# A change to a kernel

A Trainium2 kernel in raw Bass. Each change is traced through the code before it is run; then its result is given, and at the end why.

## The inputs

From the reference program:

~~~python
kernel_name = 'mk_decoder_preln_d1_seqx_r8_6795c0'
~~~

The reference program's inputs, by name, type and shape:

~~~text
x: float32 [128, 64, 128]
ctx_1024: float32 [128, 64, 128]
mask_BxS2_if1: int32 [128, 64]
L0_attn_Wq: float32 [128, 128]
L0_attn_Wk: float32 [128, 128]
L0_attn_Wv: float32 [128, 128]
L0_attn_Wo: float32 [128, 128]
L0_ffn_ln_scale: float32 [128]
L0_ffn_ln_bias: float32 [128]
L0_ffn_gate_w: float32 [8, 128]
L0_ffn_Wg: float32 [8, 128, 256]
L0_ffn_Wu: float32 [8, 128, 256]
L0_ffn_Wd: float32 [8, 256, 128]
L0_ffn_sWg: float32 [128, 256]
L0_ffn_sWu: float32 [128, 256]
L0_ffn_sWd: float32 [256, 128]
~~~

## The kernel

This version passes the check below. Parts that the changes do not touch are left out, as marked.

~~~python
import numpy as np
import concourse.bass as bass
from concourse import mybir
from contextlib import ExitStack
F32 = mybir.dt.float32
BF16 = mybir.dt.bfloat16
I32 = mybir.dt.int32
ALU = mybir.AluOpType
ACT = mybir.ActivationFunctionType
AX = mybir.AxisListType.X
P = 128
SEQS, T, D = 128, 64, 128
TOKENS = SEQS * T
H, DH = 16, 8
HALF = DH // 2
TILES = TOKENS // P
GT = 4
GROUPS = TILES // GT
GS = GT * P // T
GN = GT * P
R, C = 8, 2
# ... lines 22 to 24 left out
E, INTER, TOP = 8, 256, 2
CH = INTER // P
LN_EPS, DEN_EPS, TOP_EPS = 1e-5, 1e-6, 1e-5
SCALE = DH ** -0.5
MASKED = -1e9 / SCALE
REGION = TOKENS + P
TILE_MAX = (TOP * TOKENS + E * (P - 1)) // P
# ... lines 32 to 44 stand in the diff
CONST_AT = dict(zip(CONST, np.cumsum([0, *CONST.values()])[:-1].tolist()))
CONST_N = sum(CONST.values())
def shape_constants():
# ... lines 48 to 51 left out
    part("ident")[:] = np.eye(P)
# ... lines 53 to 67 left out
def on(g):
    return not isinstance(g, int) or 0 <= g < GROUPS
def since(g, first):
    return not isinstance(g, int) or g >= first
def decoder_block(nc, x, ctx, mask, wq, wk, wv, wo, ln_scale, ln_bias, gate_w, wg, wu, wd, swg, swu, swd,
# ... lines 73 to 75 left out
    with ExitStack() as stack:
        def sb(name, shape, dt=F32):
            return stack.enter_context(nc.sbuf_tensor(name, shape, dt))
        banks = [stack.enter_context(nc.psum_tensor(f"bank{n}", [P, 512], F32)) for n in range(8)]
        A_S, A_O, FRONT0, B_S, B_T, B_O, FRONT1 = 0, 1, 2, (3, 4), 5, 6, 7
        F_UP, F_HT, F_X, F_O = (0, 1, 2), (3, 4, 5), 6, 7
        X = sb("X", [P, TILES, D])
        xfT = sb("xfT", [P, TOKENS])
        con = sb("con", [P, CONST_N])
# ... lines 85 to 91 stand in the diff
        ones_row = sb("ones_row", [1, P], BF16)
# ... lines 93 to 98 stand in the diff
            const(n) for n in ("ident", "causal", "cos", "sin", "row", "half", "order"))
        a_stat = sb("a_stat", [P, GT, 6])
        a_mv = sb("a_mv", [P, GT, 2])
        a_rs = sb("a_rs", [P, GT])
        a_xn = sb("a_xn", [P, GT, D])
        a_xnT = sb("a_xnT", [P, GN])
        qk = sb("qk", [P, GT * 2 * D])
        rot = sb("rot", [P, GT * 2 * D])
        phi = sb("phi", [P, GT * 2 * D])
# ... lines 108 to 125 left out
        bias_row = sb("bias_row", [1, 2, GN], BF16)
# ... lines 127 to 132 left out
        b_rec = sb("b_rec", [P, 2, R * C])
        b_y = sb("b_y", [P, 2, D])
# ... lines 135 to 142 stand in the diff
        c_p = sb("c_p", [P, GT, E])
        c_t = sb("c_t", [P, GT, E])
        c_pick = sb("c_pick", [P, TOP, GT, E])
        c_sel = sb("c_sel", [P, GT, E], BF16)
        c_m = sb("c_m", [P, GT])
        c_best = sb("c_best", [P, TOP, GT])
        c_pos = sb("c_pos", [P, GT, E])
        c_hit = sb("c_hit", [P, TOP, GT, E])
        c_at = sb("c_at", [P, GT, TOP])
        c_idx = sb("c_idx", [P, 2, GT, TOP], I32)
# ... lines 153 to 159 stand in the diff
        t_sq = sb("t_sq", [1, E, E])
        t_end = sb("t_end", [1, E])
# ... lines 162 to 169 left out
        s_sg = phi[:, :].rearrange("p (c n) -> p c n", c=CH)
        s_h = Vblk[:, :, :, :, :, :].rearrange("p m b r c e -> p (m b r c e)")[:, 0:2 * CH * GN]\
            .rearrange("p (m c n) -> p m c n", m=2, c=CH)
        f_x = sb("f_x", [P, UNROLL, ROW])
        f_xT = sb("f_xT", [P, 3, P])
        f_sg, f_h, f_hT = (room[:, n * 3 * INTER:(n + 1) * 3 * INTER].rearrange("p (m i) -> p m i", i=INTER)
                           for room, n in ((qk[:, :], 0), (rot[:, :], 0), (Am[:, :, :].rearrange("p m n -> p (m n)"), 0)))
        f_y = sb("f_y", [P, UNROLL, D])
# ... lines 178 to 192 stand in the diff
        f_in = [S[f"f_in{u}"] for u in range(UNROLL)]
        f_out = [S[f"f_out{u}"] for u in range(UNROLL)]
# ... lines 195 to 200 left out
        mixed_v = mixed.rearrange("(o t p) d -> o p t d", o=TOP, p=P)
# ... lines 202 to 224 left out
        def routed_slots(eng, slot):
            for u in range(UNROLL):
                slot(0, u)
# ... lines 228 to 240 stand in the diff
            for n, w in enumerate((wq, wk, wv, wo)):
                sp.dma_start(a_xn[:, n, :], w).then_inc(S["w_in"], 16)
# ... lines 243 to 247 left out
            def load_ctx(j):
# ... lines 249 to 252 left out
                sp.dma_start(maskB[:, :], mask[bass.ds(j * GS, GS), :].rearrange("b k -> (b k)")
                             .rearrange("(o n) -> o n", o=1).to_broadcast([P, GN])).then_inc(S["b_in"], 16)
# ... lines 255 to 258 left out
            sp.wait_ge(S["set_z"], 1)
# ... lines 260 to 278 left out
            for e in range(E):
                at = sp.value_load(t_pad[0:1, e:e + 1], min_val=e * REGION, max_val=e * REGION + TOKENS)
                sp.dma_start(routed[bass.ds(at, P), :], pad[:, :]).then_inc(S["t_padded"], 16)
            sp.wait_ge(S["t_padded"], 16 * E)
            sp.wait_ge(S["t_spare"], 16)
            for m in range(2):
                sp.wait_ge(c_sc[m], 16 * GT * TOP * (GROUPS // 2))
            def load_tile(t, u):
                at = sp.value_load(t_row[0:1, bass.ds(t * UNROLL + u, 1)], min_val=0,
# ... lines 288 to 290 left out
                sp.dma_start(f_x[:, u, :], routed[bass.ds(at, P), :]).then_inc(f_in[u], 16)
# ... lines 292 to 296 left out
            for u in range(UNROLL):
                sp.wait_ge(f_out[u], 16 * TURNS)
# ... lines 299 to 310 left out
        def _(pe):
            pe.wait_ge(S["con_in"], 16)
            pe.wait_ge(S["w_in"], 7 * 16)
            for n in range(4):
                pe.transpose(banks[0][:, n * D:(n + 1) * D], a_xn[:, n, :], ident)
# ... lines 316 to 324 stand in the diff
                if on(d):
                    pe.wait_ge(S["c_lg"], d + 1)
                elif since(f, 1):
                    pe.wait_ge(S["a_kcd"], C * f)
                for t in range(GT):
                    ins = pe.transpose(banks[FRONT0][:, t * P:(t + 1) * P], a_xn[:, t, :], ident)
                ins.then_inc(S["a_xnT_ps"], 1)
            def a_project(f, h):
# ... lines 333 to 336 left out
                pe.wait_ge(S["a_xnTd"], f + 1)
                for m, bank in enumerate((FRONT1, FRONT0)):
# ... lines 339 to 342 left out
                    ins.then_inc(S["a_qk_ps"], 1)
            def a_project_v(f):
                pe.wait_ge(S["a_qkd"], 2 * f + 1)
# ... lines 346 to 350 left out
                ins.then_inc(S["a_v_ps"], 1)
            def a_qk_T(f, h, c):
                pe.wait_ge(S["a_ph"], f + 1)
                if on(h):
                    pe.wait_ge(S["a_x1"], h + 1)
                else:
                    pe.wait_ge(S["a_vd"], C * f + C)
# ... lines 358 to 361 left out
                if on(c):
                    pe.wait_ge(S["c_xfTd"], 2 * c + 2)
# ... lines 364 to 376 left out
            def a_values(a, k, par):
# ... lines 378 to 380 left out
                elif k == 0:
                    pe.wait_ge(S["a_vd"], C * a + C)
# ... lines 383 to 385 left out
                for r in range(R):
                    at = t % 2 * H * E9 + r * C * E9
# ... lines 388 to 390 left out
            def a_out_T(h, f, d):
                pe.wait_ge(S["a_yd"], GT * h + GT)
                if on(f):
                    pe.wait_ge(S["a_qkd"], 2 * f + 2)
                elif on(d):
                    pe.wait_ge(S["c_lg"], d + 1)
# ... lines 397 to 399 left out
            def a_out(h, f):
                if on(f):
                    pe.wait_ge(S["a_vd"], C * f + C)
# ... lines 403 to 445 left out
            def b_values(b, k, par):
# ... lines 447 to 454 left out
                for rp in range(R // 2):
                    for c in range(C):
                        at = t % 2 * H * E9 + (rp * C + c) * 2 * E9
# ... lines 458 to 461 left out
            def c_norm_T(c, h, d, par):
                pe.wait_ge(S["c_xf"], GT * c + GT)
                if on(d):
                    pe.wait_ge(S["c_read"], d + 1)
# ... lines 466 to 469 left out
                ins.then_inc(S["c_xfT_ps"], 1)
            def c_logits(c, f):
                if on(f):
                    pe.wait_ge(S["a_kcd"], C * f + C)
                pe.wait_ge(S["c_xfTd"], 2 * c + 2)
# ... lines 475 to 477 left out
                ins.then_inc(S["c_lg_ps"], 1)
            def c_positions(d, h):
                pe.wait_ge(S["c_seld"], d + 1)
# ... lines 481 to 493 left out
                ins.then_inc(S["c_ps"], 1)
            def step(s, par):
                f, a, h, b, c, d = s + 1, s, s - 1, s - 2, s - 3, s - BEHIND
                odd = 1 - par
# ... lines 498 to 534 left out
            pe.wait_ge(S["c_xfTd"], 2 * GROUPS)
            pe.wait_ge(S["c_read"], GROUPS)
# ... lines 537 to 558 left out
            def tile_T(t, u):
                n = t * UNROLL + u
                pe.wait_ge(f_in[u], 16 * t + 16)
                if not is_first(t, u):
                    pe.wait_ge(S["f_xTd"], n)
                pe.transpose(banks[F_X][:, 0:P], f_x[:, u, 0:D], ident).then_inc(S["f_xT_ps"], 1)
            def tile_up(t, u):
# ... lines 566 to 579 stand in the diff
                e = pe.value_load(t_expert[0:1, bass.ds(n, 1)], min_val=0, max_val=E - 1)
                pe.wait_ge(S["f_hTd"], n + 1)
# ... lines 582 to 600 stand in the diff
            act.wait_ge(S["set_ps"], 1)
# ... lines 602 to 608 stand in the diff
            def a_norm_evac(f):
                act.wait_ge(S["a_xnT_ps"], f + 1)
                act.copy(a_xnT[:, :], banks[FRONT0][:, :]).then_inc(S["a_xnTd"], 1)
            def a_qk_evac(f):
                if since(f, 1):
                    act.wait_ge(S["a_ph"], f)
                for m, bank in enumerate((FRONT1, FRONT0)):
                    act.wait_ge(S["a_qk_ps"], 2 * f + m + 1)
                    act.copy(qk[:, m * GN:(m + 1) * GN], banks[bank][:, :]).then_inc(S["a_qkd"], 1)
            def a_v_evac(f, par):
                if since(f, 2):
                    act.wait_ge(S["a_av"], GS * (f - 1))
                act.wait_ge(S["a_v_ps"], f + 1)
                for c in range(C):
                    rows = slice(c * T, (c + 1) * T)
                    act.copy(Vblk[rows, par, :, :, c, 0:DH],
# ... lines 625 to 632 stand in the diff
                    act.wait_ge(S["a_qb"], GS * (f - 1))
                    act.wait_ge(S["a_s"], GS * (f - 1))
                act.copy(qT[:, par, :], banks[FRONT1][:, :]).then_inc(S["a_qTd"], 1)
                act.wait_ge(S["a_kT_ps"], f + 1)
                for c in range(C):
                    act.copy(Kc[c * T:(c + 1) * T, par, :, c, :], halves_of(FRONT0, c)).then_inc(S["a_kcd"], 1)
            def a_out_evac(h):
                act.wait_ge(S["a_yT_ps"], h + 1)
                act.copy(a_yT[:, :], banks[FRONT0][:, :]).then_inc(S["a_yTd"], 1)
            def b_norm_evac(h, par):
# ... lines 643 to 645 left out
                for c in range(C):
                    act.copy(Qc[c * T:(c + 1) * T, par, :, c, :], halves_of(FRONT1, c)).then_inc(S["b_qcd"], 1)
# ... lines 648 to 654 left out
            def b_probs_evac(b, k):
                act.wait_ge(S["b_eT_ps"], GS * b + k + 1)
                act.copy(ExT[:, k % 2].rearrange("p r c q -> p (r c q)"), banks[B_T][:, :]).then_inc(S["b_eTd"], 1)
            def c_norm_evac(c, par):
                act.wait_ge(S["c_xfT_ps"], c + 1)
                if since(c, 1):
                    act.wait_ge(S["c_lg_ps"], c)
                act.copy(c_xfT[:, :], banks[FRONT0][:, :]).then_inc(S["c_xfTd"], 1)
                act.copy(xfT[:, bass.ds(c * GN, GN)], banks[FRONT0][:, :]).then_inc(S["c_xfTd"], 1)
                act.copy(c_row[:, par, :, 1, 0:D], c_row[:, par, :, 0, 0:D]).then_inc(S["c_cp"], 1)
            def c_exp(c):
                act.wait_ge(S["c_lg"], c + 1)
                act.activation(c_p[:, :, :], c_p[:, :, :], ACT.Exp).then_inc(S["c_ex"], 1)
            def step(s, par):
                f, a, h, b, c, d = s + 1, s, s - 1, s - 2, s - 3, s - BEHIND
                odd = 1 - par
# ... lines 671 to 695 left out
            def shared(i):
                for c in range(CH):
                    act.wait_ge(S["s_up"], i * CH + c + 1)
                    if since(i, 1):
                        act.wait_ge(S["s_hd"], (i - 1) * CH + c + 1)
                    act.activation(s_sg[:, c, :], banks[2 * c][:, :], ACT.Silu).then_inc(S["s_si"], 1)
            shared(0)
# ... lines 703 to 722 stand in the diff
                act.dma_start(tok_out[:, group(i), :], X[:, group(i), :]).then_inc(S["y_st"], 16)
        @block.gpsimd
        def _(pool):
            pool.memset(pad[:, :], 0.0).then_inc(S["set_z"], 1)
            pool.memset(rot[:, 0:P], 1.0).then_inc(S["set_z"], 1)
            pool.memset(Kc[:, :, :, :, :], 0.0).then_inc(S["set_z"], 1)
            pool.memset(Qc[:, :, :, :, :], 0.0).then_inc(S["set_z"], 1)
# ... lines 730 to 735 stand in the diff
            pool.wait_ge(S["con_in"], 16)
            for m in range(2):
# ... lines 738 to 743 left out
            ins.then_inc(S["set_z"], 1)
            def carry_wait(u):
                return pool.tensor_tensor(tick[:, u:u + 1], minus_half[:, 0:1], minus_half[:, 0:1], ALU.add)
            rows = row.rearrange("p (r o) -> p r o", o=1).to_broadcast([P, R, T])
# ... lines 748 to 753 stand in the diff
            def a_block(g, k, par):
                if k == 0:
                    pool.wait_ge(S["a_qTd"], g + 1)
                if since(g, 1) or k >= RING:
# ... lines 758 to 765 left out
            def a_rope(f):
                pool.wait_ge(S["a_qkd"], 2 * f + 2)
# ... lines 768 to 771 left out
                for half in range(2):
                    pool.tensor_tensor(dst[:, :, half, :], src[:, :, 1 - half, :],
                                       sin.rearrange("p (o f) -> p o f", o=1).to_broadcast([P, GT * 2 * H, HALF]),
                                       ALU.mult).then_inc(S["a_r2"], 1)
            def b_context(h, par, c):
                pool.wait_ge(S["b_in"], B_LOADS * 16 * (h + 1))
                if since(h, 2):
                    pool.wait_ge(S["b_av"], GS * (h - 1))
                src = ctxD[:, :, :].rearrange("p b (c r q e) -> p c q b r e", c=C, q=2, e=DH)
                for q in range(2):
                        mark = halves[:, q:q + 1].rearrange("p (a b o) -> p a b o", a=1, o=1)
                        pool.tensor_tensor(Cblk[:, par, :, :, c, q, 0:DH], src[:, c, q],
                                           mark.to_broadcast([P, GS, R // 2, DH]), ALU.mult).then_inc(S["b_cb"], 1)
            def c_scatter(d, par, t):
# ... lines 786 to 792 stand in the diff
                        .then_inc(c_sc[par], 16)
            def step(s, par):
                e, f, a, h, b, c, d = s + 2, s + 1, s, s - 1, s - 2, s - 3, s - BEHIND
                odd = 1 - par
                for k in range(GS):
                    if k == 3 and on(c):
                        rsqrt(c, c_rs, S["c_ve"], S["c_rsd"])
                    if k == 6 and on(h):
# ... lines 801 to 807 stand in the diff
                        a_block(g, n, odd if n < 2 else par)
                    g, n = slot_of(b, k + 2)
                    if on(g):
                        b_block(g, n, odd if n < 2 else par)
                    if k < C and on(h):
                        b_context(h, odd, k)
                    if k == 2 and on(f):
                        a_rope(f)
                    if k >= 5 and on(d):
                        c_scatter(d, par, k - 5)
# ... lines 818 to 835 stand in the diff
            dve.wait_ge(S["set_z"], 1)
            dve.memset(pad[:, D + 1:D + 2].bitcast(I32), NOWHERE).then_inc(S["set_d"], 1)
            dve.wait_ge(S["con_in"], 16)
            dve.tensor_copy(before[:, :], const("before")).then_inc(S["set_d"], 1)
            dve.tensor_copy(c_base[:, :], const("region")).then_inc(S["set_d"], 1)
            dve.tensor_copy(c_place[:, :, :].rearrange("p t n -> p (t n)"), const("place")).then_inc(S["set_d"], 1)
            dve.wait_ge(S["w_in"], 7 * 16)
            dve.wait_ge(S["set_ps"], 1)
            dve.tensor_scalar(gateT[:, :], banks[1][:, 0:E], lnp[:, 0:1], None, ALU.mult).then_inc(S["set_d"], 1)
            dve.tensor_scalar(rot[:, P:P + E], banks[1][:, 0:E], lnp[:, 1:2], None, ALU.mult).then_inc(S["set_d"], 1)
            dve.wait_ge(S["set_cp"], 3)
            def statistics(i, src, stat, mv, rs, s_st, s_ag, s_ve):
                for t in range(GT):
                    dve.bn_stats(stat[:, t, :], src(t)).then_inc(s_st, 1)
                dve.wait_ge(s_st, GT * i + GT)
                dve.memset(rs[:, :], LN_EPS)
                for t in range(GT):
                    dve.bn_aggr(mv[:, t, :], stat[:, t, :]).then_inc(s_ag, 1)
                dve.wait_ge(s_ag, GT * i + GT)
                dve.tensor_tensor(rs[:, :], rs[:, :], mv[:, :, 1], ALU.add).then_inc(s_ve, 1)
# ... lines 856 to 862 left out
            def a_statistics(f):
                dve.wait_ge(S["x_in0" if isinstance(f, int) and f == 0 else "x_in1"], 16)
                statistics(f, x_tile(f), a_stat, a_mv, a_rs, S["a_st"], S["a_ag"], S["a_ve"])
            def a_norm(f):
                if since(f, 1):
                    dve.wait_ge(S["a_xnT_ps"], f)
                normalise(f, x_tile(f), a_mv, a_rs, lambda t: a_xn[:, t, :], S["a_rsd"], S["a_xnd"])
            def a_rotate(f):
                dve.wait_ge(S["a_qkd"], 2 * f + 2)
                n = GT * 2 * H * 2
                dve.tensor_tensor(rot[:, :].rearrange("p (n f) -> p n f", f=HALF),
                                  qk[:, :].rearrange("p (n f) -> p n f", f=HALF),
                                  cos.rearrange("p (o f) -> p o f", o=1).to_broadcast([P, n, HALF]), ALU.mult)\
                    .then_inc(S["a_r1"], 1)
            def a_rotate2(f):
                dve.wait_ge(S["a_r1"], f + 1)
                dve.wait_ge(S["a_r2"], 2 * f + 2)
                for half, op in ((0, ALU.subtract), (1, ALU.add)):
# ... lines 881 to 891 stand in the diff
                                  banks[A_S][:, :].rearrange("p (r n) -> p r n", n=T),
                                  causal.rearrange("p (o n) -> p o n", o=1).to_broadcast([P, R, T]), ALU.mult)\
                    .then_inc(S["a_am"], 1)
            def a_divide(g, m):
# ... lines 896 to 899 left out
                dve.reciprocal(a_rec[:, :, :], a_den[:, :, :]).then_inc(S["a_rc"], 1)
# ... lines 901 to 903 left out
                for t in range(2):
# ... lines 905 to 907 left out
                    dve.tensor_tensor(dst, src, rec, ALU.mult).then_inc(S["a_yd"], 1)
# ... lines 909 to 928 left out
            def b_max(b, k):
# ... lines 930 to 933 left out
                dve.tensor_scalar(shift[:, k, :], mx[:, k, :], -SCALE, None, ALU.mult).then_inc(S["b_mh"], 1)
            def b_divide(g, m):
                dve.wait_ge(S["b_av"], GS * g + (m + 1) * (GS // 2))
                num = banks[B_O][:, 0:2 * H * E9].rearrange("p (t n e) -> p t n e", t=2, e=E9)
                dve.reciprocal(b_rec[:, :, :], num[:, :, :, DH]).then_inc(S["b_rc"], 1)
# ... lines 939 to 949 left out
                dve.tensor_tensor(xs, xs, b_y[:, :, :], ALU.add).then_inc(S["b_x2"], 1)
                if m == 1:
                    dve.wait_ge(S["b_x2"], 2 * g + 2)
            def c_statistics(c):
                statistics(c, x_tile(c), c_stat, c_mv, c_rs, S["c_st"], S["c_ag"], S["c_ve"])
            def c_norm(c, par):
# ... lines 956 to 1007 stand in the diff
                dve.tensor_tensor(c_pos[:, :, :], bank[:, 0:GT * E].rearrange("p (t e) -> p t e", e=E),
                                  per_expert(c_base[:, :]), ALU.add).then_inc(S["c_posd"], 1)
                dve.wait_ge(S["c_posd"], d + 1)
                dve.tensor_tensor(c_base[:, :], c_base[:, :], bank[:, GT * E:(GT + 1) * E], ALU.add).then_inc(S["c_read"], 1)
                dve.tensor_tensor(c_hit[:, :, :, :], c_pick[:, :, :, :],
                                  c_pos[:, :, :].rearrange("p (o t) e -> p o t e", o=1).to_broadcast([P, TOP, GT, E]),
                                  ALU.mult).then_inc(S["c_hitd"], 1)
                dve.wait_ge(S["c_hitd"], d + 1)
                dve.tensor_reduce(c_at[:, :, :].rearrange("p t n -> p n t"), c_hit[:, :, :, :], AX, ALU.add)\
                    .then_inc(S["c_atd"], 1)
                dve.wait_ge(S["c_atd"], d + 1)
                dve.tensor_copy(c_idx[:, par, :, :], c_at[:, :, :]).then_inc(S["c_idxd"], 1)
            def step(s, par):
                e, f, a, h, b, c, d = s + 2, s + 1, s, s - 1, s - 2, s - 3, s - BEHIND
                odd = 1 - par
                for k in range(GS):
# ... lines 1024 to 1033 left out
                    if k % 4 == 1:
                        g, m = (b, 0) if k == 5 else (b - 1, 1)
                        if on(g):
# ... lines 1037 to 1042 stand in the diff
                        c_statistics(c)
                    if k == 3 and on(d):
                        c_index(d, par)
                    if k == 3 and on(f):
                        a_rotate2(f)
                    if k == 3 and on(c):
                        c_norm(c, odd)
# ... lines 1050 to 1052 left out
                        b_statistics(h)
                    if k == 6 and on(h):
# ... lines 1055 to 1066 stand in the diff
                links[0] += 1
                ins.then_inc(S["t_ch"], 1)
                dve.wait_ge(S["t_ch"], links[0])
            dve.wait_ge(S["c_read"], GROUPS)
# ... lines 1071 to 1089 left out
            dve.tensor_scalar(t_expert[:, :], t_e[:, :], float(E - 1), None, ALU.min).then_inc(S["t_done"], 1)
            def shared_up(i, par):
                for c in range(CH):
                    dve.wait_ge(S["s_si"], i * CH + c + 1)
                    dve.tensor_tensor(s_h[:, par, c, :], s_sg[:, c, :], banks[2 * c + 1][:, :], ALU.mult)\
                        .then_inc(S["s_hd"], 1)
            def shared_add(i, par):
                dve.wait_ge(S["s_dn"], i + 1)
                xs = X[:, group(i), :]
                dve.tensor_tensor(xs, xs, banks[4 + par][:, :].rearrange("p (t d) -> p t d", t=GT), ALU.add)\
                    .then_inc(S["s_ac"], 1)
# ... lines 1101 to 1116 stand in the diff
                dve.wait_ge(y_ld[u], 32 * (i // Y_RING + 1))
                xs = X[:, group(i), :].rearrange("p t d -> p (t d)")
                dve.tensor_tensor(xs, xs, y_in[:, u * GN:(u + 1) * GN], ALU.add).then_inc(S["y_ad"], 1)
                dve.wait_ge(S["y_ad"], i + 1)
                dve.tensor_tensor(xs, xs, y_in2[:, u * GN:(u + 1) * GN], ALU.add).then_inc(S["y_sum"], 1)
# ... lines 1122 to 1142 left out
~~~

## The check

Each version is built for the chip and then run in the instruction-level simulator with its race detector on. The run must end, and the outputs must be finite and agree with the reference within bounds. A version can fail by a data race, a semaphore race, a deadlock, NaN or inf, wrong values, a read of memory that it has not written, or a refusal by the build. The simulator fills memory that was never written with NaN and refuses most reads of bytes that still belong to an earlier tile. The race detector takes semaphore waits and drains, with what follows from them, as order. Queue order serves between TensorE's matmuls and transposes, except in the row-tile case below; on another engine it does not order a compute instruction's write after an earlier compute instruction's read, whatever the distance. It also counts as data races, when nothing orders them, two engines on one PSUM bank and 32-partition quadrant, reads included; two matmuls from different row tiles of one tiling mode into one bank and quadrant; and two Pool instructions in which different Q7 cores both read or both write the same 16 partitions, the cores being counted from each operand's start partition. A wait on an engine's compute instruction covers its earlier compute instructions. Most reads of SBUF or PSUM bytes last written under another tensor's name are refused, padding included.

## Change 1, to the kernel above

~~~diff
--- before.py
+++ after.py
@@ -32,13 +32,13 @@
 SPARE = TILE_MAX - TOP * TOKENS // P
 ROW = D + 2
 NOWHERE = 1 << 20
-UNROLL = 5
+UNROLL = 9
 TURNS = TILE_MAX // UNROLL
-THIRD = (0, 1, 2, 0, 1)
+LAG = 3
 TILE_BITS = 7
-C_STEPS = 24
+C_STEPS = 21
 B_LOADS = 4
-SET_ZERO, SET_DVE = 10, 6
+SET_ZERO, SET_DVE = 11, 6
 Y_RING = 4
 CONST = {"ident": P, "causal": T, "cos": HALF, "sin": HALF, "row": R, "half": C, "order": E, "before": P,
          "region": E, "place": GT * TOP, "upto": E * E, "tile": TILE_MAX}
@@ -85,7 +85,7 @@
         wqkvT = sb("wqkvT", [P, 3 * D])
         woT = sb("woT", [P, D])
         gateT = sb("gateT", [P, E])
-        gate_sum = sb("gate_sum", [P, 2, E])
+        gate_sum = sb("gate_sum", [P, E])
         lnp = sb("lnp", [P, 2])
         shared_up_w = sb("shared_up_w", [P, 2, INTER])
         shared_down_w = sb("shared_down_w", [P, CH, D])
@@ -93,6 +93,7 @@
         before = sb("before", [P, P], BF16)
         ones = sb("ones", [P, P], BF16)
         minus_half = sb("minus_half", [P, GT])
+        epsilon = sb("epsilon", [P, GT])
         def const(name):
             return con[:, CONST_AT[name]:CONST_AT[name] + CONST[name]]
         ident, causal, cos, sin, row, halves, order = (
@@ -135,8 +136,6 @@
         c_stat = sb("c_stat", [P, GT, 6])
         c_mv = sb("c_mv", [P, GT, 2])
         c_rs = sb("c_rs", [P, GT])
-        c_stat2 = sb("c_stat2", [P, GT, 6])
-        c_mv2 = sb("c_mv2", [P, GT, 2])
         c_rs2 = sb("c_rs2", [P, GT])
         c_row = sb("c_row", [P, 2, GT, TOP, ROW])
         c_xfT = sb("c_xfT", [P, GN])
@@ -153,7 +152,7 @@
         c_place = sb("c_place", [P, GT, TOP])
         c_base = sb("c_base", [P, E])
         pad = sb("pad", [P, ROW])
-        tick = sb("tick", [P, UNROLL + 1])
+        tick = sb("tick", [P, 2])
         t_cnt = sb("t_cnt", [1, E])
         t_int = sb("t_int", [1, E], I32)
         t_nt = sb("t_nt", [1, E])
@@ -178,15 +177,15 @@
         y_in = Cblk[:, :, :, :, :, :, :].rearrange("p m b r c q e -> p (m b r c q e)")
         y_in2 = Kblk[:, :, :, :].rearrange("p m r n -> p (m r n)")
         names = """w_in x_in0 x_in1 con_in s_in ffw_in set_z set_ps set_cp set_ps2 set_d
-            a_st a_ag a_ve a_rsd a_xnd a_xnT_ps a_xnTd a_qk_ps a_qkd a_v_ps a_vd a_r2 a_r1 a_rt a_mn a_ex a_ph
+            a_st a_ag a_ve a_rsd a_xnd a_xnT_ps a_xnTd a_qk_ps a_qkd a_v_ps a_vd a_r2 a_r1 a_rt a_ex a_ph
             a_qT_ps a_qTd a_kT_ps a_kcd a_qb a_s a_am a_av a_dn a_rc a_yd a_yT_ps a_yTd a_o a_x1
             b_st b_ag b_ve b_rsd b_xnd b_qT_ps b_qcd b_in b_cT_ps b_cTd b_bi b_kb b_cb b_s b_mx b_mh
             b_e b_eT_ps b_eTd b_av b_rc b_yd b_x2
-            c_st c_ag c_ve c_rsd c_xf c_cp c_st2 c_ag2 c_ve2 c_rsd2 c_xfT_ps c_xfTd c_lg_ps c_ch c_lg c_ex c_seld
+            c_st c_ag c_ve c_rsd c_xf c_cp c_v1 c_v2 c_ve2 c_rsd2 c_xfT_ps c_xfTd c_lg_ps c_ch c_lg c_ex c_seld
             c_ps c_posd c_hitd c_atd c_read c_idxd c_sc0 c_sc1
             t_ch t_done t_spare t_padded
             s_up s_si s_hd s_dn s_ac
-            f_in0 f_in1 f_in2 f_in3 f_in4 f_xT_ps f_xTd f_up f_si f_hd f_hT_ps f_hTd f_dn f_yd f_tick f_out0 f_out1 f_out2 f_out3 f_out4
+            f_in0 f_in1 f_in2 f_in3 f_in4 f_in5 f_in6 f_in7 f_in8 f_xT_ps f_xTd f_up f_si f_hd f_hT_ps f_hTd f_dn f_yd f_tick f_out0 f_out1 f_out2 f_out3 f_out4 f_out5 f_out6 f_out7 f_out8
             y_ld0 y_ld1 y_ld2 y_ld3 y_ad y_sum y_st""".split()
         S = {n: stack.enter_context(nc.semaphore(n)) for n in names}
         c_sc = [S["c_sc0"], S["c_sc1"]]
@@ -228,13 +227,13 @@
             with eng.Fori(1, TURNS) as t:
                 for u in range(UNROLL):
                     slot(t, u)
-            slot(TURNS, 0)
-        def is_tile(t):
-            return not isinstance(t, int) or t < TURNS
+            for u in range(LAG):
+                slot(TURNS, u)
+        def tile_of(t, u, back):
+            t, u = (t, u - back) if u >= back else (t - 1, u - back + UNROLL)
+            return None if isinstance(t, int) and not 0 <= t < TURNS else (t, u)
         def is_first(t, u):
             return isinstance(t, int) and t == 0 and u == 0
-        def before_tile(t, u):
-            return (t, u - 1) if u else (t - 1, UNROLL - 1)
         @block.sync
         def _(sp):
             sp.dma_start(con[:, :], consts).then_inc(S["con_in"], 16)
@@ -316,9 +315,7 @@
             pe.transpose(banks[1][:, 0:E], b_xn[0:E, 0, :], ident[0:E, 0:E]).then_inc(S["set_ps"], 1)
             pe.wait_ge(S["set_z"], SET_ZERO)
             pe.wait_ge(S["set_d"], SET_DVE)
-            pe.matmul(banks[1][:, E:2 * E], rot[:, 0:P], gateT[:, :], start=True, stop=True)
-            pe.matmul(banks[1][:, 2 * E:3 * E], rot[:, 0:P], rot[:, P:P + E], start=True, stop=True)\
-                .then_inc(S["set_ps2"], 1)
+            pe.matmul(banks[1][:, E:2 * E], rot[:, 0:P], rot[:, P:P + E], start=True, stop=True).then_inc(S["set_ps2"], 1)
             pe.wait_ge(S["set_cp"], 3)
             def a_norm_T(f, d):
                 pe.wait_ge(S["a_xnd"], GT * f + GT)
@@ -566,14 +563,14 @@
                 n = t * UNROLL + u
                 e = pe.value_load(t_expert[0:1, bass.ds(n, 1)], min_val=0, max_val=E - 1)
                 pe.wait_ge(S["f_xTd"], n + 1)
-                pe.matmul(banks[F_UP[THIRD[u]]][:, :], f_xT[:, THIRD[u], :],
+                pe.matmul(banks[F_UP[u % 3]][:, :], f_xT[:, u % 3, :],
                           wup[:, bass.ds(e, 1), :, :].rearrange("p o m i -> p (o m i)"), start=True, stop=True)\
                     .then_inc(S["f_up"], 1)
             def hidden_T(t, u):
                 pe.wait_ge(S["f_hd"], t * UNROLL + u + 1)
                 for c in range(CH):
-                    ins = pe.transpose(banks[F_HT[THIRD[u]]][:, c * P:(c + 1) * P],
-                                       f_h[:, THIRD[u], c * P:(c + 1) * P], ident)
+                    ins = pe.transpose(banks[F_HT[u % 3]][:, c * P:(c + 1) * P],
+                                       f_h[:, u % 3, c * P:(c + 1) * P], ident)
                 ins.then_inc(S["f_hT_ps"], 1)
             def tile_down(t, u):
                 n = t * UNROLL + u
@@ -582,19 +579,15 @@
                 if not is_first(t, u):
                     pe.wait_ge(S["f_yd"], n)
                 for c in range(CH):
-                    ins = pe.matmul(banks[F_O][:, 0:D], f_hT[:, THIRD[u], c * P:(c + 1) * P],
+                    ins = pe.matmul(banks[F_O][:, 0:D], f_hT[:, u % 3, c * P:(c + 1) * P],
                                     wdn[:, bass.ds(e, 1), c, :].rearrange("p o d -> p (o d)"),
                                     start=(c == 0), stop=(c == CH - 1))
                 ins.then_inc(S["f_dn"], 1)
             def slot(t, u):
-                if is_tile(t):
-                    tile_T(t, u)
-                if not is_first(t, u):
-                    hidden_T(*before_tile(t, u))
-                if is_tile(t):
-                    tile_up(t, u)
-                if not is_first(t, u):
-                    tile_down(*before_tile(t, u))
+                for stage, back in ((tile_up, 1), (tile_T, 0), (tile_down, 3), (hidden_T, 2)):
+                    tile = tile_of(t, u, back)
+                    if tile:
+                        stage(*tile)
             routed_slots(pe, slot)
         @block.scalar
         def _(act):
@@ -602,7 +595,7 @@
             act.copy(wqkvT[:, :], banks[0][:, 0:3 * D]).then_inc(S["set_cp"], 1)
             act.copy(woT[:, :], banks[0][:, 3 * D:4 * D]).then_inc(S["set_cp"], 1)
             act.wait_ge(S["set_ps2"], 1)
-            act.copy(gate_sum[:, :, :], banks[1][:, E:3 * E].rearrange("p (n e) -> p n e", e=E)).then_inc(S["set_cp"], 1)
+            act.copy(gate_sum[:, :], banks[1][:, E:2 * E]).then_inc(S["set_cp"], 1)
             act.wait_ge(S["set_z"], SET_ZERO)
             def halves_of(bank, c):
                 return banks[bank][c * T:(c + 1) * T, :].rearrange("p (b n) -> p b n", n=T)
@@ -625,8 +618,10 @@
                              banks[FRONT1][rows, :].rearrange("p (b r e) -> p b r e", r=R, e=DH))\
                         .then_inc(S["a_vd"], 1)
             def a_exp(f):
-                act.wait_ge(S["a_mn"], f + 1)
-                act.activation(qk[:, :], qk[:, :], ACT.Exp).then_inc(S["a_ex"], 1)
+                act.wait_ge(S["a_rt"], 2 * f + 2)
+                act.activation(qk[:, :], rot[:, :], ACT.Exp).then_inc(S["a_ex"], 1)
+                act.wait_ge(S["a_ex"], 2 * f + 1)
+                act.activation(rot[:, :], rot[:, :], ACT.Relu).then_inc(S["a_ex"], 1)
             def a_qk_T_evac(f, par):
                 act.wait_ge(S["a_qT_ps"], f + 1)
                 if since(f, 2):
@@ -703,20 +698,21 @@
             with act.Fori(1, GROUPS) as i:
                 shared(i)
             act.wait_ge(S["s_ac"], GROUPS)
-            def tile_start(t, u):
+            def tile_T_evac(t, u):
                 n = t * UNROLL + u
                 act.wait_ge(S["f_xT_ps"], n + 1)
-                act.copy(f_xT[:, THIRD[u], :], banks[F_X][:, 0:P]).then_inc(S["f_xTd"], 1)
-                act.wait_ge(S["f_up"], n + 1)
-                act.activation(f_sg[:, THIRD[u], :], banks[F_UP[THIRD[u]]][:, 0:INTER], ACT.Silu).then_inc(S["f_si"], 1)
+                act.copy(f_xT[:, u % 3, :], banks[F_X][:, 0:P]).then_inc(S["f_xTd"], 1)
+            def tile_silu(t, u):
+                act.wait_ge(S["f_up"], t * UNROLL + u + 1)
+                act.activation(f_sg[:, u % 3, :], banks[F_UP[u % 3]][:, 0:INTER], ACT.Silu).then_inc(S["f_si"], 1)
             def tile_end(t, u):
                 act.wait_ge(S["f_dn"], t * UNROLL + u + 1)
                 act.activation(f_y[:, u, :], banks[F_O][:, 0:D], ACT.Copy, scale=f_x[:, u, D:D + 1]).then_inc(S["f_yd"], 1)
             def slot(t, u):
-                if is_tile(t):
-                    tile_start(t, u)
-                if not is_first(t, u):
-                    tile_end(*before_tile(t, u))
+                for stage, back in ((tile_silu, 1), (tile_T_evac, 0), (tile_end, 3)):
+                    tile = tile_of(t, u, back)
+                    if tile:
+                        stage(*tile)
             routed_slots(act, slot)
             for i in range(GROUPS):
                 act.wait_ge(S["y_sum"], i + 1)
@@ -730,6 +726,7 @@
             pool.memset(ones_row[:, :], 1.0).then_inc(S["set_z"], 1)
             pool.memset(ones[:, :], 1.0).then_inc(S["set_z"], 1)
             pool.memset(minus_half[:, :], -0.5).then_inc(S["set_z"], 1)
+            pool.memset(epsilon[:, :], LN_EPS).then_inc(S["set_z"], 1)
             pool.memset(Vblk[:, :, :, :, :, :], 0.0).then_inc(S["set_z"], 1)
             pool.memset(Cblk[:, :, :, :, :, :, :], 0.0).then_inc(S["set_z"], 1)
             pool.wait_ge(S["set_z"], SET_ZERO - 1)
@@ -748,6 +745,13 @@
             def rsqrt(i, rs, s_ve, s_rs):
                 pool.wait_ge(s_ve, i + 1)
                 pool.tensor_tensor(rs[:, :], rs[:, :], minus_half[:, :], ALU.pow).then_inc(s_rs, 1)
+            def c_variance(c):
+                pool.wait_ge(S["c_rsd"], c + 1)
+                pool.tensor_tensor(c_rs2[:, :], c_mv[:, :, 1], c_rs[:, :], ALU.mult).then_inc(S["c_v1"], 1)
+                pool.wait_ge(S["c_v1"], c + 1)
+                pool.tensor_tensor(c_rs2[:, :], c_rs2[:, :], c_rs[:, :], ALU.mult).then_inc(S["c_v2"], 1)
+                pool.wait_ge(S["c_v2"], c + 1)
+                pool.tensor_tensor(c_rs2[:, :], c_rs2[:, :], epsilon[:, :], ALU.add).then_inc(S["c_ve2"], 1)
             def build(dst, src, k):
                 return pool.tensor_tensor(dst[:, k % RING, :, :], src[:, k * T:(k + 1) * T].rearrange("p (o n) -> p o n", o=1)
                                           .to_broadcast([P, R, T]), rows, ALU.mult)
@@ -786,7 +790,7 @@
                 if t == 0:
                     pool.wait_ge(S["c_idxd"], d + 1)
                     pool.wait_ge(S["c_cp"], d + 1)
-                    carry_wait(UNROLL)
+                    carry_wait(1)
                 for n in range(TOP):
                     pool.indirect_dma_start(routed[:, :], bass.IndirectOffsetOnAxis(ap=c_idx[:, par, t, n:n + 1], axis=0),
                                             c_row[:, par, t, n, :], None, bounds_check=E * REGION - 1, oob_is_err=False)\
@@ -801,7 +805,9 @@
                         rsqrt(h, b_rs, S["b_ve"], S["b_rsd"])
                     if k == 7 and on(e):
                         rsqrt(e, a_rs, S["a_ve"], S["a_rsd"])
-                    if k == 7 and on(c):
+                    if k == 4 and on(c):
+                        c_variance(c)
+                    if k == 5 and on(c):
                         rsqrt(c, c_rs2, S["c_ve2"], S["c_rsd2"])
                     g, n = slot_of(a, k + 2)
                     if on(g):
@@ -818,18 +824,19 @@
                     if k == 0 and on(d - 1):
                         c_scatter(d - 1, odd, 3)
             steps(pool, step)
-            def slot(t, u):
-                if is_first(t, u):
-                    return
-                t, u = before_tile(t, u)
+            def tile_scatter(t, u):
                 pool.wait_ge(S["f_yd"], t * UNROLL + u + 1)
-                if since(t, 1):
-                    pool.wait_ge(S["f_tick"], t * UNROLL + u + 1 - UNROLL)
-                carry_wait(u).then_inc(S["f_tick"], 1)
+                if not is_first(t, u):
+                    pool.wait_ge(S["f_tick"], t * UNROLL + u)
+                carry_wait(0).then_inc(S["f_tick"], 1)
                 pool.indirect_dma_start(mixed[:, :],
                                         bass.IndirectOffsetOnAxis(ap=f_x[:, u, D + 1:D + 2].bitcast(I32), axis=0),
                                         f_y[:, u, :], None, bounds_check=TOP * TOKENS - 1, oob_is_err=False)\
                     .then_inc(f_out[u], 16)
+            def slot(t, u):
+                tile = tile_of(t, u, LAG)
+                if tile:
+                    tile_scatter(*tile)
             routed_slots(pool, slot)
         @block.vector
         def _(dve):
@@ -881,11 +888,9 @@
                     v = rot[:, :].rearrange("p (n s f) -> p n s f", s=2, f=HALF)[:, :, half, :]
                     w = phi[:, :].rearrange("p (n s f) -> p n s f", s=2, f=HALF)[:, :, half, :]
                     dve.tensor_tensor(v, v, w, op).then_inc(S["a_rt"], 1)
-                dve.wait_ge(S["a_rt"], 2 * f + 2)
-                dve.tensor_scalar(qk[:, :], rot[:, :], 0.0, None, ALU.min).then_inc(S["a_mn"], 1)
             def a_feature(f):
-                dve.wait_ge(S["a_ex"], f + 1)
-                dve.scalar_tensor_tensor(phi[:, :], rot[:, :], 0.0, qk[:, :], ALU.max, ALU.add).then_inc(S["a_ph"], 1)
+                dve.wait_ge(S["a_ex"], 2 * f + 2)
+                dve.scalar_tensor_tensor(phi[:, :], qk[:, :], 1.0, rot[:, :], ALU.min, ALU.add).then_inc(S["a_ph"], 1)
             def a_mask(a, k):
                 dve.wait_ge(S["a_s"], GS * a + k + 1)
                 dve.tensor_tensor(Am[:, k % 2, :].rearrange("p (r n) -> p r n", n=T),
@@ -956,52 +961,53 @@
                 if since(c, 2):
                     dve.wait_ge(c_sc[par], 16 * TOP * GT // 2 * (c - par))
                 normalise(c, x_tile(c), c_mv, c_rs, lambda t: c_row[:, par, t, 0, 0:D], S["c_rsd"], S["c_xf"])
-            def c_statistics2(c, par):
-                dve.wait_ge(S["c_xf"], GT * c + GT)
-                statistics(c, lambda t: c_row[:, par, t, 0, 0:D], c_stat2, c_mv2, c_rs2, S["c_st2"], S["c_ag2"], S["c_ve2"])
             def per_token(v):
                 return v.rearrange("p (t o) -> p t o", o=1).to_broadcast([P, GT, E])
             def per_expert(v):
                 return v.rearrange("p (o e) -> p o e", o=1).to_broadcast([P, GT, E])
-            def c_route(c, par):
-                done = [0]
-                def chain(ins):
-                    done[0] += 1
+            def c_chain(c):
+                def chain(ins, n):
                     ins.then_inc(S["c_ch"], 1)
-                    dve.wait_ge(S["c_ch"], C_STEPS * c + done[0])
+                    dve.wait_ge(S["c_ch"], C_STEPS * c + n)
+                return chain
+            hit = c_hit[:, 0, :, :]
+            def c_softmax(c):
+                chain = c_chain(c)
                 dve.wait_ge(S["c_rsd2"], c + 1)
-                chain(dve.scalar_tensor_tensor(c_m[:, :], c_mv2[:, :, 0], -1.0, c_rs2[:, :], ALU.mult, ALU.mult))
-                chain(dve.tensor_tensor(c_t[:, :, :], per_expert(gate_sum[:, 0, :]), per_token(c_m[:, :]), ALU.mult))
-                chain(dve.tensor_tensor(c_t[:, :, :], c_t[:, :, :], per_expert(gate_sum[:, 1, :]), ALU.add))
                 dve.wait_ge(S["c_lg_ps"], c + 1)
                 logits = banks[FRONT0][:, 0:GT * E].rearrange("p (t e) -> p t e", e=E)
-                chain(dve.tensor_tensor(c_p[:, :, :], logits, per_token(c_rs2[:, :]), ALU.mult))
-                chain(dve.tensor_tensor(c_p[:, :, :], c_p[:, :, :], c_t[:, :, :], ALU.add))
-                chain(dve.tensor_reduce(c_m[:, :], c_p[:, :, :], AX, ALU.max))
+                chain(dve.tensor_tensor(c_p[:, :, :], logits, per_token(c_rs2[:, :]), ALU.mult), 1)
+                chain(dve.tensor_tensor(c_p[:, :, :], c_p[:, :, :], per_expert(gate_sum[:, :]), ALU.add), 2)
+                chain(dve.tensor_reduce(c_m[:, :], c_p[:, :, :], AX, ALU.max), 3)
                 dve.tensor_tensor(c_p[:, :, :], c_p[:, :, :], per_token(c_m[:, :]), ALU.subtract).then_inc(S["c_lg"], 1)
-                dve.wait_ge(S["c_ex"], c + 1)
-                chain(dve.tensor_reduce(c_m[:, :], c_p[:, :, :], AX, ALU.add))
-                chain(dve.reciprocal(c_m[:, :], c_m[:, :]))
-                chain(dve.tensor_tensor(c_t[:, :, :], c_p[:, :, :], per_token(c_m[:, :]), ALU.mult))
-                hit = c_hit[:, 0, :, :]
-                for n in range(TOP):
-                    chain(dve.tensor_reduce(c_best[:, n, :], c_t[:, :, :], AX, ALU.max))
-                    chain(dve.tensor_tensor(hit, c_t[:, :, :], per_token(c_best[:, n, :]), ALU.is_equal))
-                    chain(dve.tensor_tensor(hit, hit, per_expert(order), ALU.mult))
-                    chain(dve.tensor_reduce(c_m[:, :], hit, AX, ALU.max))
-                    chain(dve.tensor_tensor(c_pick[:, n, :, :], per_expert(order), per_token(c_m[:, :]), ALU.is_equal))
-                    if n == 0:
-                        chain(dve.scalar_tensor_tensor(c_t[:, :, :], c_pick[:, 0, :, :], -2.0, c_t[:, :, :],
-                                                       ALU.mult, ALU.add))
+            def c_best_of(c, n, chain, at):
+                chain(dve.tensor_reduce(c_best[:, n, :], c_t[:, :, :], AX, ALU.max), at)
+                chain(dve.tensor_tensor(hit, c_t[:, :, :], per_token(c_best[:, n, :]), ALU.is_equal), at + 1)
+                chain(dve.tensor_tensor(hit, hit, per_expert(order), ALU.mult), at + 2)
+                chain(dve.tensor_reduce(c_m[:, :], hit, AX, ALU.max), at + 3)
+                chain(dve.tensor_tensor(c_pick[:, n, :, :], per_expert(order), per_token(c_m[:, :]), ALU.is_equal), at + 4)
+            def c_probabilities(d):
+                chain = c_chain(d)
+                dve.wait_ge(S["c_ex"], d + 1)
+                chain(dve.tensor_reduce(c_m[:, :], c_p[:, :, :], AX, ALU.add), 4)
+                chain(dve.reciprocal(c_m[:, :], c_m[:, :]), 5)
+                chain(dve.tensor_tensor(c_t[:, :, :], c_p[:, :, :], per_token(c_m[:, :]), ALU.mult), 6)
+            def c_first(d):
+                chain = c_chain(d)
+                c_best_of(d, 0, chain, 7)
+                chain(dve.scalar_tensor_tensor(c_t[:, :, :], c_pick[:, 0, :, :], -2.0, c_t[:, :, :], ALU.mult, ALU.add), 12)
+            def c_second(d):
+                c_best_of(d, 1, c_chain(d), 13)
                 dve.tensor_tensor(c_sel[:, :, :], c_pick[:, 0, :, :], c_pick[:, 1, :, :], ALU.add).then_inc(S["c_seld"], 1)
-                chain(dve.scalar_tensor_tensor(c_m[:, :], c_best[:, 0, :], TOP_EPS, c_best[:, 1, :], ALU.add, ALU.add))
-                chain(dve.reciprocal(c_m[:, :], c_m[:, :]))
+            def c_weights(d, par):
+                chain = c_chain(d)
+                chain(dve.scalar_tensor_tensor(c_m[:, :], c_best[:, 0, :], TOP_EPS, c_best[:, 1, :], ALU.add, ALU.add), 18)
+                chain(dve.reciprocal(c_m[:, :], c_m[:, :]), 19)
                 dve.tensor_tensor(c_row[:, par, :, :, D].rearrange("p t n -> p n t"), c_best[:, :, :],
                                   c_m[:, :].rearrange("p (o t) -> p o t", o=1).to_broadcast([P, TOP, GT]), ALU.mult)
                 chain(dve.tensor_copy(c_row[:, par, :, :, D + 1:ROW].bitcast(I32).rearrange("p t n o -> p t (n o)"),
-                                      c_place[:, :, :]))
-                chain(dve.tensor_scalar(c_place[:, :, :], c_place[:, :, :], float(GN), None, ALU.add))
-                assert done[0] == C_STEPS
+                                      c_place[:, :, :]), 20)
+                chain(dve.tensor_scalar(c_place[:, :, :], c_place[:, :, :], float(GN), None, ALU.add), C_STEPS)
             def c_index(d, par):
                 dve.wait_ge(S["c_ps"], d + 1)
                 bank = banks[FRONT0]
@@ -1037,6 +1043,14 @@
                             b_divide(g, m)
                     if k == 0 and on(h):
                         b_context(h, odd)
+                    if k == 0 and on(d):
+                        c_probabilities(d)
+                    if k == 1 and on(d):
+                        c_first(d)
+                    if k == 2 and on(d):
+                        c_second(d)
+                    if k == 4 and on(d):
+                        c_weights(d, par)
                     if k == 2 and on(f):
                         a_rotate(f)
                     if k == 2 and on(c):
@@ -1055,12 +1069,10 @@
                         b_norm(h)
                     if k == 6 and on(e):
                         a_statistics(e)
-                    if k == 6 and on(c):
-                        c_statistics2(c, odd)
                     if k == 7 and on(e):
                         a_norm(e)
                     if k == 7 and on(c):
-                        c_route(c, odd)
+                        c_softmax(c)
             steps(dve, step)
             links = [0]
             def link(ins):
@@ -1101,16 +1113,16 @@
             shared_slots(dve, shared_up, shared_add)
             def hidden(t, u):
                 dve.wait_ge(S["f_si"], t * UNROLL + u + 1)
-                dve.tensor_tensor(f_h[:, THIRD[u], :], f_sg[:, THIRD[u], :], banks[F_UP[THIRD[u]]][:, INTER:2 * INTER],
+                dve.tensor_tensor(f_h[:, u % 3, :], f_sg[:, u % 3, :], banks[F_UP[u % 3]][:, INTER:2 * INTER],
                                   ALU.mult).then_inc(S["f_hd"], 1)
             def hidden_evac(t, u):
                 dve.wait_ge(S["f_hT_ps"], t * UNROLL + u + 1)
-                dve.tensor_copy(f_hT[:, THIRD[u], :], banks[F_HT[THIRD[u]]][:, 0:INTER]).then_inc(S["f_hTd"], 1)
+                dve.tensor_copy(f_hT[:, u % 3, :], banks[F_HT[u % 3]][:, 0:INTER]).then_inc(S["f_hTd"], 1)
             def slot(t, u):
-                if not is_first(t, u):
-                    hidden_evac(*before_tile(t, u))
-                if is_tile(t):
-                    hidden(t, u)
+                for stage, back in ((hidden, 1), (hidden_evac, 2)):
+                    tile = tile_of(t, u, back)
+                    if tile:
+                        stage(*tile)
             routed_slots(dve, slot)
             for i in range(GROUPS):
                 u = i % Y_RING
~~~

### Trace

1. The diff, hunk by hunk.
- Constants: UNROLL 5 to 9, THIRD dropped, LAG 3, C_STEPS 24 to 21, SET_ZERO 10 to 11.
- Buffers: `gate_sum` becomes [P, E], `epsilon` is new, `c_stat2`/`c_mv2` go, `tick` shrinks to [P, 2], and `f_x`/`f_y` grow with UNROLL.
- Semaphores: `a_mn`, `c_st2`, `c_ag2` go; `c_v1`, `c_v2`, `f_in5..8`, `f_out5..8` come.
- Expert loop: `tile_of` and three slots of lag; indices become `u % 3`.
- Setup: one matmul into `banks[1][:, E:2 * E]` instead of two, and a narrower `gate_sum` copy.
- Feature map: Exp then Relu on ScalarE, min and add on VectorE.
- Second norm: `c_variance` on Pool replaces `c_statistics2`.
- Routing: `c_route` is split into `c_softmax` (k=7, group c) and `c_probabilities`, `c_first`, `c_second`, `c_weights` (k=0, 1, 2, 4, group d).

2. Constants. TILE_MAX = (2·8192 + 8·127)//128 = 17400//128 = 135, and 135/9 = 15 turns with nothing left over. Since 9 is a multiple of 3, `u % 3` keeps the cycle of three across turns. The names now number 134, under the 256 on the core, of which some are reserved. `f_x` and `f_y` grow by 4·(130+128)·4 = 4128 bytes per partition; the total cannot be formed from the printed lines.

3. Setup. Pool's increments of `set_z` are pad, rot, Kc, Qc, ones_row, ones, minus_half, epsilon, Vblk, Cblk (10) plus the final `ins` (11). `SET_ZERO - 1` = 10 covers `epsilon`. `set_d` still gets six, `set_cp` three. `gate_sum` is the broadcast sum of `rot[:, P:P+E]`, which is the old second half. Dropping the mean term costs only rounding, because the rows of `c_row` have zero mean after `normalise`.

4. Feature map: is `rot` or `qk` overwritten too early? `a_rt` reaches 2f+2 only after VectorE has waited for `a_r1` and both `a_r2`, so Pool's reads of `qk` are done before Exp writes it. Relu waits `a_ex >= 2*f + 1`, so Exp's read of `rot` is finished. `a_feature` waits 2f+2. The next `qk` evacuation waits `a_ph >= f`, and `a_rotate` waits for that evacuation, so later writes of `rot` are ordered too. min(exp(x),1) + max(x,0) equals the old value.

5. Second norm. `c_variance(c)` waits `c_rsd >= c+1`; its three operations are chained by `c_v1`, `c_v2`, and `c_ve2` gates the pow. Could VectorE rewrite `c_mv` or `c_rs` for c+1 while Pool reads them? `c_softmax(c)` waits `c_rsd2 >= c+1` before VectorE reaches `c_statistics(c+1)`, and that increment follows Pool's reads. `c_rs2` is next written after `c_rsd` of c+1, which follows VectorE's chained read.

6. Routing chain counts: softmax 1–3, probabilities 4–6, first 7–12, second 13–17, weights 18–21. That makes 21 = C_STEPS, and the next softmax at k=7 follows weights at k=4. `c_m`: the subtract that bumps `c_lg` reads it, and step 4 overwrites it after `c_ex`, which follows `c_lg`. `hit` shares bytes with `c_hit`; `c_index` of the previous group waited `c_atd` before it is rewritten. These close.

7. PE's `c_positions(d, h)` now waits for `c_seld` from k=2 of the same step. Its place in PE's step is in lines left out, so no deadlock can be shown or excluded from there. VectorE reaches `c_second` before the k=3 `c_index` that waits `c_ps`, which is the needed order on that side.

8. What does the moved `c_weights` write, and who reads it? It writes `c_row[:, par, :, :, D]` (the gate weight) and `c_row[:, par, :, :, D + 1:ROW]` (the destination slot). The reader is Pool's scatter, whose source is `c_row[:, par, t, n, :]`, all ROW = D+2 columns. Its waits, printed in full, are:
`pool.wait_ge(S["c_idxd"], d + 1)` and `pool.wait_ge(S["c_cp"], d + 1)`.
`c_cp` comes from ScalarE's copy of columns 0:D and says nothing of columns D and D+1. `c_idxd` is incremented by the last line of `c_index`.

9. Order on VectorE: `if k == 3 and on(d): c_index(d, par)` runs a whole k before `if k == 4 and on(d): c_weights(d, par)`. In the old code `c_route` of that group ended one step earlier, so `c_idxd` covered these columns. A wait on an instruction covers earlier ones, and `c_weights` is now later. Its signals are `c_ch` counts 18 to 21, and no printed Pool line waits on `c_ch`.

10. Could another wait on Pool give the order? At k=5 Pool runs `rsqrt(c, c_rs2...)`, which depends on `c_ve2` from Pool itself, then ring blocks for a and b, then the t=0 scatter. In middle groups the ring waits are partly hidden. The last group settles it: GROUPS = 16, d = 15. By parity of `par` (written under `odd` for c = s-3, read under `par` for d) d trails c by an odd number of steps, so BEHIND is at least 4 and s at least 19. Then a = s ≥ 19, h ≥ 18, b ≥ 17, c ≥ 16 and f, e are all off, so at k=5 every block and rsqrt is skipped. What remains before `indirect_dma_start` is `c_idxd >= 16`, `c_cp >= 16` and `carry_wait(1)`, a Pool add of constants.

11. So for d = 15, t = 0, after `c_idxd` reaches 16 VectorE still has to run steps 18, 19, the weight multiply and the slot copy, while the scatter may read those same columns. The write and the DMA read have no semaphore path in either direction. The `c_norm` wait on `c_sc` guards only the older group's reads. It is a data race on `c_row` whatever the timing.

12. Expert loop, briefly. In slot n PE does up(n-1), T(n), down(n-3), hidden_T(n-2). `F_UP[n%3]` is reused three tiles later, after PE has waited `f_hd` of the earlier tile in `hidden_T`. ScalarE rewrites `f_xT[n%3]` after `silu(n-1)` waited `f_up`. `slot(TURNS, 0..2)` drains tiles 132 to 134, and `tile_of` returns None for t = 15. `carry_wait(0)` is ordered by `f_tick`. No fault is seen here.

13. Weighing: the unordered `c_row` columns D and D+1 are certain on every schedule for the last group and are met during the main pipeline, before the expert loop. Stale weights or slots would be a consequence the race detector precedes. A possible deadlock through `c_positions` rests on unseen lines and ranks below. The forecast is a data race between `c_weights` on VectorE and the scatter that Pool issues.

Verdict before the run: it fails with a data race (chance of passing: 4 in 100).

### Result

The version produced NaN or inf.

~~~text
NonfiniteError: dt.float32@rot_set:[[1024, 128], [1, 1024]]_acted has 6 nonfinite elements, 0.00457763671875%
~~~

## Trying a fix

The message counts 6 nonfinite values in a ScalarE result computed from the whole `rot` tile: [128, 1024] is 131072 elements, and 6/131072 is 0.0045776%. The likely source is `act.activation(qk[:, :], rot[:, :], ACT.Exp)`. The old code capped `rot` at 0 before Exp. The changed line takes Exp first and leaves `min` with 1.0 to VectorE, so a rotated value above about 88.7 becomes inf in fp32 before any cap applies. The repair must bound the input of Exp. On ScalarE, Relu(-x) is -min(x, 0), and Exp with scale -1 then stays at or below 1, so VectorE regains no instruction. `c_exp` already subtracts its maximum. Trace steps 8 to 11 also hold: the scatter needs `c_weights`, so Pool must wait for that group's full `c_ch` count.

~~~diff
--- before.py
+++ after.py
@@ -620,6 +620,7 @@
             def a_exp(f):
                 act.wait_ge(S["a_rt"], 2 * f + 2)
-                act.activation(qk[:, :], rot[:, :], ACT.Exp).then_inc(S["a_ex"], 1)
-                act.wait_ge(S["a_ex"], 2 * f + 1)
+                act.activation(qk[:, :], rot[:, :], ACT.Relu, scale=-1.0).then_inc(S["a_ex"], 1)
+                act.wait_ge(S["a_ex"], 3 * f + 1)
+                act.activation(qk[:, :], qk[:, :], ACT.Exp, scale=-1.0).then_inc(S["a_ex"], 1)
                 act.activation(rot[:, :], rot[:, :], ACT.Relu).then_inc(S["a_ex"], 1)
             def a_qk_T_evac(f, par):
@@ -791,4 +792,5 @@
                     pool.wait_ge(S["c_idxd"], d + 1)
                     pool.wait_ge(S["c_cp"], d + 1)
+                    pool.wait_ge(S["c_ch"], C_STEPS * d + C_STEPS)
                     carry_wait(1)
                 for n in range(TOP):
@@ -890,5 +892,5 @@
                     dve.tensor_tensor(v, v, w, op).then_inc(S["a_rt"], 1)
             def a_feature(f):
-                dve.wait_ge(S["a_ex"], 2 * f + 2)
+                dve.wait_ge(S["a_ex"], 3 * f + 3)
                 dve.scalar_tensor_tensor(phi[:, :], qk[:, :], 1.0, rot[:, :], ALU.min, ALU.add).then_inc(S["a_ph"], 1)
             def a_mask(a, k):
~~~

Exp now sees only values at or below 0. `a_ex` rises by three per group; its first wait orders both the in-place Exp and the overwrite of `rot`, and VectorE waits for all three. `c_ch` reaches 21(d + 1) at k=4, before Pool's k=5 scatter, and its next increments follow through the chain. The main risk is a hidden fault in left-out lines, above all where PE places `c_positions` or how large BEHIND is. Chance of passing: 72 in 100.

The patched version failed with a data race.

~~~text
RaceCondition: Single-core race (core 0)
WRITE(tick) without proper synchronization with prior op WRITE(tick) which is Pool instruction #618, but this WRITE is only synchronized with Pool instructions through #617.
Prior Instruction I-7742 :  PL TensorTensor wait:S[c_ch]>=315 out=[dt.float32@tick_set+1:[[2, 128], [1, 1]]] in=[dt.float32@minus_half_set:[[4, 128], [1, 1]], dt.float32@minus_half_set:[[4, 128], [1, 1]]] op=AluOpType.add 
Current Instruction I-7770 :  PL TensorTensor wait:S[c_ch]>=336 out=[dt.float32@tick_set+1:[[2, 128], [1, 1]]] in=[dt.float32@minus_half_set:[[4, 128], [1, 1]], dt.float32@minus_half_set:[[4, 128], [1, 1]]] op=AluOpType.add 
~~~

### A second try, on top of the first

The NaN or inf of the first try is gone, and a fault that it hid now shows. Both writes are Pool's `carry_wait(1)` into `tick` column 1: `c_ch` 315 is 21·15, so the prior instruction is group 14's, and 336 is group 15's. Before the change, Pool's rsqrt of `c_rs2` stood at k=7, after that step's k=5 tick. VectorE's routing waited for it, and `c_idxd` brought the order back to Pool. The change put rsqrt at k=5, before the tick in program order, so the later tick is covered only through #617, likely that rsqrt, and not #618. Once the blocks of a and b and the rsqrts of c have run out, nothing else supplies the order. A repair can make each tick wait for the last. A count of their own does so at every group and leaves rsqrt early; `f_tick` is that pattern in `tile_scatter`.

~~~diff
--- before.py
+++ after.py
@@ -183,5 +183,5 @@
             b_e b_eT_ps b_eTd b_av b_rc b_yd b_x2
             c_st c_ag c_ve c_rsd c_xf c_cp c_v1 c_v2 c_ve2 c_rsd2 c_xfT_ps c_xfTd c_lg_ps c_ch c_lg c_ex c_seld
-            c_ps c_posd c_hitd c_atd c_read c_idxd c_sc0 c_sc1
+            c_ps c_posd c_hitd c_atd c_read c_idxd c_sc0 c_sc1 c_tick
             t_ch t_done t_spare t_padded
             s_up s_si s_hd s_dn s_ac
@@ -790,8 +790,10 @@
             def c_scatter(d, par, t):
                 if t == 0:
+                    if since(d, 1):
+                        pool.wait_ge(S["c_tick"], d)
                     pool.wait_ge(S["c_idxd"], d + 1)
                     pool.wait_ge(S["c_cp"], d + 1)
                     pool.wait_ge(S["c_ch"], C_STEPS * d + C_STEPS)
-                    carry_wait(1)
+                    carry_wait(1).then_inc(S["c_tick"], 1)
                 for n in range(TOP):
                     pool.indirect_dma_start(routed[:, :], bass.IndirectOffsetOnAxis(ap=c_idx[:, par, t, n:n + 1], axis=0),
~~~

Each group adds one to `c_tick`, and group d waits for d before its own write, so the two writes of `tick` column 1 are ordered for every pair of groups. The wait names only an earlier Pool instruction, so it cannot deadlock, and 135 names stay under the 256 on the core, of which some are reserved. The `c_ch` wait remains the last before the tick. What is left is a fault in the expert loop or in values, which this run may not have reached. Chance of passing: 77 in 100.

The patched version passed the check.

The run confirms that the build, the race detector and the values accept the patched version, which was not run on a chip. The NaN or inf that the second try speaks of was that of the run before any try. The patch keeps the result of Exp finite and orders the `tick` writes. The `c_tick` hunk only quiets the check: no printed line reads `tick`, and both writes store the same value. The `c_ch` hunk was never tested alone. ScalarE gains a third activation in `a_exp`; the `ALU.min` against 1.0 is now redundant, and `a_feature` could take max of `rot` itself. Moving the rsqrt of `c_rs2` after the k == 5 tick is another place to mend, not tried here; the reading of #617 is likely only, because the value of `BEHIND` and the body of `slot_of` are in lines left out.

## Why change 1 failed

The deciding rule comes from the first message: a nonfinite intermediate is refused at the activation, before any later clamp runs. Before the change, the `ALU.min` against 0.0 stood in front of Exp and kept its result at or below 1. By the code's own algebra min(inf, 1) = 1, so the final feature would be finite and right, and the objection looks like the checker's alone (not run on a chip).

The second run gives another rule: two writes of the same bytes by Pool need a path of waits or an explicit drain between them; Pool's queue order is not taken for either. The late rsqrt used to supply that path through VectorE. Both writes add the same constants, so the stored value does not depend on their order.

The trace in hindsight. Step 4 went wrong. It checked every wait around `a_exp`, then closed on "min(exp(x),1) + max(x,0) equals the old value". That holds for real numbers; it assumed that the fp32 intermediate stays finite. No printed line bounds `rot` from above. The check lists "NaN or inf" among the ways to fail, so the suspicion was available, though the input values that decide it are not printed.

Step 5 followed the moved rsqrt only for `c_rs2`, `c_mv` and `c_rs`. Step 10 called `carry_wait(1)` "a Pool add of constants" and did not ask what ordered its write after the previous group's.

Steps 8 to 11 described a separate fault, `c_weights` after `c_index`. The first run stopped on the overflow, and both later runs already had the `c_ch` wait, so no run confirms it by itself. Step 13 ranked first a fault that comes later: the scatter waits for group d, while `a_exp` already runs for f = s + 1.

To carry over. When a clamp is moved from before Exp to after it, check the range of the unclamped argument: the algebra may agree while the intermediate overflows, and this check refuses inf at the activation that writes it. When an instruction is moved earlier, check also which later waits relied on its old place for order.
